# A change to a kernel

A Trainium2 kernel in Tile for eight cores. Each change is traced through the code before it is run; then its result is given, and at the end why.

## The inputs

From the reference program:

~~~python
kernel_name = 'mk_prb_d1_jaxref_r8_84eb24'
~~~

The reference program's inputs, by name, type and shape, before any split over the cores:

~~~text
L0_attn_hidden_states: bfloat16 [2, 1024, 256]
L0_attn_basis_q: bfloat16 [64, 256]
L0_attn_phase_q: bfloat16 [256, 64]
L0_attn_amp_q: bfloat16 [256, 64]
L0_attn_basis_k: bfloat16 [64, 256]
L0_attn_phase_k: bfloat16 [256, 64]
L0_attn_amp_k: bfloat16 [256, 64]
L0_attn_basis_v: bfloat16 [64, 256]
L0_attn_phase_v: bfloat16 [256, 64]
L0_attn_amp_v: bfloat16 [256, 64]
L0_attn_basis_o: bfloat16 [64, 256]
L0_attn_phase_o: bfloat16 [256, 64]
L0_attn_amp_o: bfloat16 [256, 64]
L0_ffn_w_norm: bfloat16 [256]
L0_ffn_w_router: bfloat16 [256, 32]
L0_ffn_w_gate: bfloat16 [32, 256, 176]
L0_ffn_w_up: bfloat16 [32, 256, 176]
L0_ffn_w_down: bfloat16 [32, 176, 256]
L0_ffn_sw_gate: bfloat16 [256, 704]
L0_ffn_sw_up: bfloat16 [256, 704]
L0_ffn_sw_down: bfloat16 [704, 256]
L0_ffn_w_shared_gate: bfloat16 [256, 1]
~~~

## The kernel

This version passes the check below.

~~~python
import numpy as np
import concourse.bass as bass
import concourse.tile as tile
from concourse import mybir
F32 = mybir.dt.float32
BF = mybir.dt.bfloat16
I32 = mybir.dt.int32
U32 = mybir.dt.uint32
ACT = mybir.ActivationFunctionType
ALU = mybir.AluOpType
AX = mybir.AxisListType
ET = mybir.EngineType
PSUM = bass.MemoryType.PSUM
DRAM = bass.MemoryType.DRAM
MAGIC = 12582912.0
H = 256
MAT = "qkvo"
def input_shard_spec():
    ep = ("core_a", "core_b", "hbm")
    return {
        "L0_ffn_w_gate": (ep, None, None),
        "L0_ffn_w_up": (ep, None, None),
        "L0_ffn_w_down": (ep, None, None),
    }
def _layout(parts):
    offs, n = {}, 0
    for name, w in parts:
        offs[name] = (n, w)
        n += w
    return offs, n
CB, NCB = _layout([("ident", 128), ("nident", 128), ("tris", 128), ("ones", 128), ("iota32", 32)])
CF, NCF = _layout([("iota16", 16), ("iota8", 8), ("tok", 16), ("mE", 32), ("mHi", 128), ("Esel", 4),
                   ("gE", 32), ("krow", 1), ("hm", 2)])
def _consts():
    p = np.arange(128)
    cb = np.zeros((128, NCB), np.float32)
    cf = np.zeros((128, NCF), np.float32)
    def put(a, lay, name, v):
        o, w = lay[name]
        a[:, o:o + w] = v
    put(cb, CB, "ident", np.eye(128))
    put(cb, CB, "nident", -np.eye(128))
    put(cb, CB, "tris", (p[:, None] < p[None, :]).astype(np.float32))
    put(cb, CB, "ones", 1.0)
    put(cb, CB, "iota32", np.arange(32)[None, :])
    put(cf, CF, "iota16", np.arange(16)[None, :])
    put(cf, CF, "iota8", np.arange(8)[None, :])
    cj = np.arange(16)
    put(cf, CF, "tok", (cj // 2 * 256 + cj % 2)[None, :] + 2 * p[:, None])
    e_of, hi_of = p // 16, p % 16
    col = np.arange(32)
    put(cf, CF, "mE", (e_of[:, None] == col[None, :] // 8).astype(np.float32))
    col = np.arange(128)
    put(cf, CF, "mHi", (hi_of[:, None] == col[None, :] // 8).astype(np.float32))
    put(cf, CF, "Esel", (e_of[:, None] == np.arange(4)[None, :]).astype(np.float32))
    e = np.arange(32)
    put(cf, CF, "gE", (e // 4 * 512 + e % 4)[None, :])
    put(cf, CF, "krow", (p % 32 == 16).astype(np.float32)[:, None])
    put(cf, CF, "hm", 0.25 * (p[:, None] // 32 % 2 == np.arange(2)[None, :]))
    return cb, cf
def kernel(tc, ins, outs):
    nc = tc.nc
    I = {k.replace("L0_ffn_", "").replace("L0_attn_", ""): v for k, v in ins.items()}
    out = outs[0]
    pid = nc.partition_id()
    cb_np, cf_np = _consts()
    import ml_dtypes
    cb_d = nc.inline_tensor(cb_np.astype(ml_dtypes.bfloat16), name="own_cb")
    cf_d = nc.inline_tensor(cf_np, name="own_cf")
    groups = [list(range(8))]
    xflat = I["hidden_states"].rearrange("b s h -> (b s) h")
    with (
        tc.tile_pool(name="w", bufs=1) as wp,
        tc.tile_pool(name="d", bufs=1, space=DRAM) as dp,
        tc.tile_pool(name="psS", bufs=2, space=PSUM) as psS,
        tc.tile_pool(name="psT", bufs=2, space=PSUM) as psT,
        tc.tile_pool(name="psV", bufs=1, space=PSUM) as psV,
        tc.tile_pool(name="psM", bufs=1, space=PSUM) as psM,
        tc.tile_pool(name="work", bufs=2) as wk,
        tc.manual_schedule(engines={ET.PE, ET.DVE, ET.Activation, ET.Pool}),
    ):
        def T(shape, dt, name):
            return wp.tile(shape, dt, name=name)
        xb = T([128, 4, 2, H], BF, "xb")
        ph = T([128, 4, 2, 64], BF, "ph")
        am = T([128, 4, 2, 64], BF, "am")
        bas = T([64, 4, H], BF, "bas")
        cb = T([128, NCB], BF, "cb")
        cf = T([128, NCF], F32, "cf")
        wn = T([128, 2], BF, "wn")
        wr = T([128, 2, 33], BF, "wr")
        swg = T([128, 2, 704], BF, "swg")
        swu = T([128, 2, 704], BF, "swu")
        swd = T([128, 6, H], BF, "swd")
        wg = T([128, 4, 2, 176], BF, "wg")
        wu = T([128, 4, 2, 176], BF, "wu")
        wd = T([88, 4, 2, H], BF, "wd")
        def ld_ph(eng, i):
            eng.dma_start(out=ph[:, i], in_=I[f"phase_{MAT[i]}"].rearrange("(a p) h -> p a h", p=128))
        def ld_am(eng, i):
            eng.dma_start(out=am[:, i], in_=I[f"amp_{MAT[i]}"].rearrange("(a p) h -> p a h", p=128))
        def ld_bas(eng, i):
            eng.dma_start(out=bas[:, i], in_=I[f"basis_{MAT[i]}"][:, :])
        dmy = T([128, 1], F32, "dmy")
        wt = T([64, 2, 16, 32], BF, "wt")
        Va = T([128, 8, 16, 17], BF, "Va")
        Mz = T([128, 2, 4, 2, 128], BF, "Mz")
        mh = T([128, 10], F32, "mh")
        nc.vector.memset(dmy[:], 0.0)
        nc.vector.memset(mh[:], -0.5)
        nc.vector.memset(wt[:], 0.0)
        nc.vector.memset(Va[:, :, :, 16:17], 1.0)
        nc.vector.memset(Mz[:], 0.0)
        ld_ph(nc.scalar, 1)
        ld_ph(nc.scalar, 0)
        nc.scalar.dma_start(out=cb[:], in_=cb_d[:, :])
        ld_am(nc.scalar, 1)
        ld_am(nc.scalar, 0)
        nc.scalar.activation(out=dmy[:], in_=dmy[:], func=ACT.Sin)
        base = (pid // 4) * 1024
        for i in range(4):
            row = base + ((pid + i) % 4) * 256
            nc.sync.dma_start(
                out=xb[:, i], in_=xflat[bass.ds(row, 256), :].rearrange("(p j) h -> p j h", j=2))
            if i == 0:
                ld_bas(nc.sync, 1)
            if i == 1:
                ld_bas(nc.sync, 0)
        nc.gpsimd.dma_start(out=cf[:], in_=cf_d[:, :])
        ld_ph(nc.sync, 2)
        ld_ph(nc.sync, 3)
        nc.sync.dma_start(out=wn[:], in_=I["w_norm"].rearrange("(a p) -> p a", p=128))
        nc.sync.dma_start(out=wr[:, :, 0:32], in_=I["w_router"].rearrange("(a p) e -> p a e", p=128))
        nc.sync.dma_start(out=wr[:, :, 32:33], in_=I["w_shared_gate"].rearrange("(a p) e -> p a e", p=128))
        ld_am(nc.sync, 2)
        ld_am(nc.sync, 3)
        ld_bas(nc.sync, 2)
        ld_bas(nc.sync, 3)
        for e in range(4):
            nc.sync.dma_start(out=wg[:, e], in_=I["w_gate"][e].rearrange("(a p) f -> p a f", p=128))
            nc.sync.dma_start(out=wu[:, e], in_=I["w_up"][e].rearrange("(a p) f -> p a f", p=128))
            nc.sync.dma_start(out=wd[:, e], in_=I["w_down"][e].rearrange("(f p) h -> p f h", p=88))
        nc.sync.dma_start(out=swg[:], in_=I["sw_gate"].rearrange("(a p) f -> p a f", p=128))
        nc.sync.dma_start(out=swu[:], in_=I["sw_up"].rearrange("(a p) f -> p a f", p=128))
        nc.sync.dma_start(out=swd[:, 0:5], in_=I["sw_down"][0:640].rearrange("(a p) h -> p a h", p=128))
        nc.sync.dma_start(out=swd[:64, 5], in_=I["sw_down"][640:704])
        def C(name, n=128):
            lay, t = (CB, cb) if name in CB else (CF, cf)
            o, w = lay[name]
            return t[:n, o:o + w]
        def pM(name):
            return psM.tile([128, 512], F32, tag="M", name=name)
        def pT(name):
            return psT.tile([128, 512], F32, tag="T", name=name)
        def pS(name):
            return psS.tile([128, 1024], F32, tag="S", name=name)
        y = T([128, 512], F32, "y")
        kk = T([128, 512], F32, "kk")
        sn = T([128, 512], F32, "sn")
        W = T([128, 4, 2, 64], BF, "W")
        def cos_a(i2):
            c = slice(i2 * 256, i2 * 256 + 256)
            src = ph[:, 2 * i2:2 * i2 + 2].rearrange("p a b c -> p (a b c)")
            nc.vector.tensor_scalar(out=y[:, c], in0=src, scalar1=float(1 / (2 * np.pi)), scalar2=0.25,
                                    op0=ALU.mult, op1=ALU.add)
            nc.vector.tensor_scalar(out=kk[:, c], in0=y[:, c], scalar1=MAGIC, scalar2=-MAGIC, op0=ALU.add, op1=ALU.add)
            nc.vector.tensor_tensor(out=y[:, c], in0=y[:, c], in1=kk[:, c], op=ALU.subtract)
            nc.scalar.activation(out=sn[:, c], in_=y[:, c], func=ACT.Sin, scale=6.283185)
        def cos_b(i2):
            c = slice(i2 * 256, i2 * 256 + 256)
            nc.vector.tensor_tensor(out=W[:, 2 * i2:2 * i2 + 2].rearrange("p a b c -> p (a b c)"), in0=sn[:, c],
                                    in1=am[:, 2 * i2:2 * i2 + 2].rearrange("p a b c -> p (a b c)"), op=ALU.mult)
        st = T([128, 8, 6], F32, "st")
        mv = T([128, 8, 2], F32, "mv")
        nmr = T([128, 8], F32, "nmr")
        def xstats(i):
            for t in (2 * i, 2 * i + 1):
                nc.vector.bn_stats(out=st[:, t], in_=xb[:, t // 2, t % 2])
            for t in (2 * i, 2 * i + 1):
                nc.vector.bn_aggr(out=mv[:, t], in_=st[:, t])
        vv = T([128, 10], F32, "vv")
        rr_ = T([128, 10], F32, "rr_")
        rstd = rr_[:, 2:10]
        s_own = rr_[:, 0:2]
        def xrstd(i0, i1):
            c = slice(2 * i0, 2 * i1)
            nc.vector.tensor_scalar(out=vv[:, 2 + 2 * i0:2 + 2 * i1], in0=mv[:, c, 1], scalar1=1e-5, scalar2=None,
                                    op0=ALU.add)
            lo_ = 2 + 2 * i0
            if i0 == 0:
                lo_ = 0
                nc.vector.tensor_scalar(out=vv[:, 0:2], in0=mv[:, 0:2, 1], scalar1=1.0 + 1e-6, scalar2=1e-11,
                                        op0=ALU.mult, op1=ALU.add)
            e = slice(lo_, 2 + 2 * i1)
            nc.gpsimd.tensor_tensor(out=rr_[:, e], in0=vv[:, e], in1=mh[:, e], op=ALU.pow)
        xn = T([128, 8, H], BF, "xn")
        xnT = T([128, 2, 1024], BF, "xnT")
        def xnorm(i):
            for t in (2 * i, 2 * i + 1):
                nc.vector.tensor_scalar(out=xn[:, t], in0=xb[:, t // 2, t % 2], scalar1=mv[:, t, 0:1],
                                        scalar2=rstd[:, t:t + 1], op0=ALU.subtract, op1=ALU.mult)
        def xnorm_act(i):
            c = slice(2 * i, 2 * i + 2)
            nc.vector.scalar_tensor_tensor(out=nmr[:, c], in0=mv[:, c, 0], scalar=-1.0, in1=rstd[:, c],
                                           op0=ALU.mult, op1=ALU.mult)
            for t in (2 * i, 2 * i + 1):
                nc.scalar.activation(out=xn[:, t], in_=xb[:, t // 2, t % 2], func=ACT.Identity,
                                     scale=rstd[:, t:t + 1], bias=nmr[:, t:t + 1])
        def xtr(i, eng):
            ps = pT("psx")
            psb = ps[:, 0:256].bitcast(BF).rearrange("p (a t q) -> p a t q", a=2, t=2)
            for a in range(2):
                for t in range(2):
                    nc.tensor.transpose(psb[:, a, t], xn[:, 2 * i + t, a * 128:(a + 1) * 128], C("ident"))
            o = xnT[:, :, i * 256:(i + 1) * 256].rearrange("p a (t q) -> p a t q", t=2)
            if eng == "v":
                nc.vector.tensor_copy(out=o, in_=psb)
            else:
                nc.scalar.copy(o, psb)
        MTg = T([128, 4, 2, 2, 128], BF, "MTg")
        MTvo = T([128, 2, 2, H], BF, "MTvo")
        wt2 = T([64, 2, H], BF, "wt2")
        def w_tr(i2):
            ps = pM("psw")
            psb = ps[:64, 0:256].bitcast(BF)
            for m in range(2):
                for a in range(2):
                    nc.tensor.transpose(psb[:, m * 256 + a * 128:m * 256 + (a + 1) * 128], W[:, 2 * i2 + m, a], C("ident"))
            if i2 == 0:
                nc.scalar.copy(wt[:, :, :, 0:16], psb.rearrange("p (m h d) -> p m h d", m=2, d=16))
            else:
                nc.scalar.copy(wt2[:].rearrange("p m h -> p (m h)"), psb)
        def mt_g(g, ps):
            for m in range(2):
                for a in range(2):
                    c = (2 * m + a) * 128
                    nc.tensor.matmul(ps[:, c:c + 128], lhsT=bas[:, m, a * 128:(a + 1) * 128],
                                     rhs=wt[:, m, 4 * g:4 * g + 4].rearrange("p h d -> p (h d)"), start=True, stop=True)
            nc.scalar.copy(MTg[:, g].rearrange("p m a c -> p (m a c)"), ps[:, 0:512])
        def mt_vo(m, ps):
            for a in range(2):
                nc.tensor.matmul(ps[:, a * 256:(a + 1) * 256], lhsT=bas[:, 2 + m, a * 128:(a + 1) * 128],
                                 rhs=wt2[:, m], start=True, stop=True)
            nc.scalar.copy(MTvo[:, m].rearrange("p a c -> p (a c)"), ps[:, 0:512])
        KT = T([128, 4, 1024], BF, "KT")
        QTm = T([128, 4, 2, 256], BF, "QTm")
        QAm = T([128, 4, 2, 256], BF, "QAm")
        def kproj(g, hf, ps, eng):
            for a in range(2):
                nc.tensor.matmul(ps[:, 0:512], lhsT=MTg[:, g, 1, a], rhs=xnT[:, a, hf * 512:(hf + 1) * 512],
                                 start=(a == 0), stop=(a == 1))
            o = KT[:, g, hf * 512:(hf + 1) * 512]
            if eng == "v":
                nc.vector.tensor_scalar(out=o, in0=ps[:, 0:512], scalar1=C("krow"), scalar2=None, op0=ALU.add)
            else:
                nc.scalar.activation(out=o, in_=ps[:, 0:512], func=ACT.Identity, bias=C("krow"))
        def qproj(g, ps):
            for a in range(2):
                nc.tensor.matmul(ps[:, 0:256], lhsT=MTg[:, g, 0, a], rhs=xnT[:, a, 0:256], start=(a == 0), stop=(a == 1))
            for sl in range(2):
                nc.scalar.activation(out=QTm[:, g, sl], in_=ps[:, 0:256], func=ACT.Copy, scale=C("hm")[:, sl:sl + 1])
        def vproj(t2, ps):
            for t in range(2):
                kt = 2 * t2 + t
                for a in range(2):
                    nc.tensor.matmul(ps[:, t * 256:(t + 1) * 256], lhsT=xnT[:, a, kt * 128:(kt + 1) * 128],
                                     rhs=MTvo[:, 0, a], start=(a == 0), stop=(a == 1))
            nc.scalar.copy(Va[:, 2 * t2:2 * t2 + 2, :, 0:16], ps[:, 0:512].rearrange("p (t h d) -> p t h d", t=2, d=16))
        cos_a(0)
        xstats(0)
        cos_b(0)
        w_tr(0)
        xstats(1)
        xrstd(0, 2)
        mt_g(0, pM("psm0"))
        xstats(2)
        xnorm(0)
        xtr(0, "s")
        xnorm_act(1)
        xstats(3)
        xrstd(2, 4)
        cos_a(1)
        xtr(1, "v")
        qproj(0, pM("psq"))
        kproj(0, 0, pS("psk"), "s")
        xnorm(2)
        xnorm_act(3)
        xtr(2, "v")
        cos_b(1)
        xtr(3, "v")
        kproj(0, 1, pS("psk"), "v")
        nc.scalar.activation(out=dmy[:], in_=dmy[:], func=ACT.Exp)
        xs = T([128, 2, H], BF, "xs")
        xT = T([128, 2, 256], BF, "xT")
        x2T = T([128, 2, 256], BF, "x2T")
        wnf = T([128, 2], F32, "wnf")
        wrf = T([128, 2, 33], F32, "wrf")
        whl = T([128, 2, 2, 33], BF, "whl")
        csum = T([128, 33], F32, "csum")
        nmean = T([128, 2], F32, "nmean")
        lg = T([128, 2, 33], F32, "lg")
        m8 = T([128, 2, 8], F32, "m8")
        i8 = T([128, 2, 8], U32, "i8")
        idxf = T([128, 2, 4], BF, "idxf")
        eq = T([128, 2, 4, 32], BF, "eq")
        mk = T([128, 2, 32], BF, "mk")
        mk2 = T([128, 2, 2, 32], BF, "mk2")
        amask = T([128, 8, 2, 32], BF, "amask")
        R = {}
        def rt_pool():
            nc.gpsimd.tensor_copy(out=wnf[:], in_=wn[:])
            for a in range(2):
                nc.gpsimd.tensor_scalar(out=wrf[:, a], in0=wr[:, a], scalar1=wnf[:, a:a + 1], scalar2=None, op0=ALU.mult)
            nc.gpsimd.tensor_copy(out=whl[:, 0], in_=wrf[:])
            nc.gpsimd.tensor_tensor(out=whl[:, 1], in0=wrf[:], in1=whl[:, 0], op=ALU.subtract)
            nc.gpsimd.tensor_scalar(out=nmean[:], in0=mv[:, 0:2, 0], scalar1=-1.0, scalar2=None, op0=ALU.mult)
        def rt_xT():
            ps = pM("psxT")
            psb = ps[:, 0:256].bitcast(BF).rearrange("p (a t q) -> p a t q", a=2, t=2)
            for a in range(2):
                for t in range(2):
                    nc.tensor.transpose(psb[:, a, t], xb[:, 0, t, a * 128:(a + 1) * 128], C("ident"))
            nc.scalar.copy(xT[:].rearrange("p a (t q) -> p a t q", t=2), psb)
        def rt_mm():
            ps = pM("psr")
            R["ps"] = ps
            k = 0
            for a in range(2):
                for hl in range(2):
                    nc.tensor.matmul(ps[:, 0:33], lhsT=C("ones"), rhs=whl[:, hl, a], start=(k == 0), stop=(k == 3))
                    k += 1
            for j in range(2):
                k = 0
                for a in range(2):
                    for hl in range(2):
                        nc.tensor.matmul(ps[:, 64 + j * 33:97 + j * 33], lhsT=xT[:, a, j * 128:(j + 1) * 128],
                                         rhs=whl[:, hl, a], start=(k == 0), stop=(k == 3))
                        k += 1
            nc.scalar.copy(csum[:], ps[:, 0:33])
        def rt_top():
            ps = R["ps"]
            for j in range(2):
                nc.vector.scalar_tensor_tensor(out=lg[:, j], in0=csum[:], scalar=nmean[:, j:j + 1],
                                               in1=ps[:, 64 + j * 33:97 + j * 33], op0=ALU.mult, op1=ALU.add)
                nc.vector.tensor_scalar(out=lg[:, j], in0=lg[:, j], scalar1=s_own[:, j:j + 1], scalar2=None, op0=ALU.mult)
                nc.vector.max(out=m8[:, j], in_=lg[:, j, 0:32])
                nc.vector.max_index(out=i8[:, j], in_max=m8[:, j], in_values=lg[:, j, 0:32])
            nc.vector.tensor_copy(out=idxf[:], in_=i8[:, :, 0:4])
            iota32b = C("iota32").unsqueeze(1).unsqueeze(1).to_broadcast([128, 2, 4, 32])
            nc.vector.tensor_tensor(out=eq[:], in0=idxf[:].unsqueeze(3).to_broadcast([128, 2, 4, 32]), in1=iota32b,
                                    op=ALU.is_equal)
            nc.vector.tensor_tensor(out=mk2[:], in0=eq[:, :, 0:2], in1=eq[:, :, 2:4], op=ALU.add)
            nc.vector.tensor_tensor(out=mk[:], in0=mk2[:, :, 0], in1=mk2[:, :, 1], op=ALU.add)
        def rt_bcast():
            with tc.collective(replica_groups=groups, shared_outs=[amask[:]], sems=1) as cc:
                (recv,) = cc.sems
                inc = cc.remote_dma_broadcast_einops(amask[:], mk[:], remote_sem=recv, repeat="R p j e -> S p R j e")
                cc.wait_inc(recv, inc, acquire=[amask[:]])
        nm0 = T([128, 2], F32, "nm0")
        zs = T([128, 2], F32, "zs")
        ex = T([128, 2, 33], F32, "ex")
        w4 = T([128, 2, 4], F32, "w4")
        rz = T([128, 2], F32, "rz")
        sg = T([128, 2], F32, "sg")
        def rt_w():
            nc.gpsimd.tensor_scalar(out=nm0[:], in0=m8[:, :, 0], scalar1=-1.0, scalar2=None, op0=ALU.mult)
            for j in range(2):
                nc.scalar.activation(out=ex[:, j, 0:32], in_=lg[:, j, 0:32], func=ACT.Exp, bias=nm0[:, j:j + 1],
                                     accum_out=zs[:, j:j + 1])
                nc.scalar.activation(out=w4[:, j], in_=m8[:, j, 0:4], func=ACT.Exp, bias=nm0[:, j:j + 1])
            nc.scalar.activation(out=sg[:], in_=lg[:, :, 32], func=ACT.Tanh, scale=0.5)
            nc.gpsimd.tensor_scalar(out=sg[:], in0=sg[:], scalar1=0.25, scalar2=0.25, op0=ALU.mult, op1=ALU.add)
        def rt_w2():
            nc.vector.reciprocal(out=rz[:], in_=zs[:])
            for j in range(2):
                nc.gpsimd.tensor_scalar(out=w4[:, j], in0=w4[:, j], scalar1=rz[:, j:j + 1], scalar2=0.5,
                                        op0=ALU.mult, op1=ALU.mult)
        def x2_a():
            for j in range(2):
                nc.vector.tensor_scalar(out=xs[:, j], in0=xb[:, 0, j], scalar1=mv[:, j, 0:1],
                                        scalar2=s_own[:, j:j + 1], op0=ALU.subtract, op1=ALU.mult)
        xtab = dp.tile([8, 128, 512], BF, name="xtab")
        def x2_bcast():
            with tc.collective(replica_groups=groups, shared_outs=[xtab[:]], sems=1) as cc:
                (recv,) = cc.sems
                inc = cc.remote_dma_broadcast_einops(xtab[:], xs[:].rearrange("p j h -> p (j h)"), remote_sem=recv,
                                                     repeat="R p f -> S R p f")
                cc.wait_inc(recv, inc, acquire=[xtab[:]])
        def x2_b():
            ps = pM("psx2")
            psb = ps[:, 0:256].bitcast(BF).rearrange("p (a t q) -> p a t q", a=2, t=2)
            for a in range(2):
                for t in range(2):
                    nc.tensor.transpose(psb[:, a, t], xs[:, t, a * 128:(a + 1) * 128], C("ident"))
            for a in range(2):
                nc.scalar.activation(out=x2T[:, a].rearrange("p (t q) -> p t q", t=2), in_=psb[:, a],
                                     func=ACT.Copy, scale=wnf[:, a:a + 1])
        pos = T([128, 8, 2, 32], F32, "pos")
        pm = T([128, 16, 4], F32, "pm")
        hi = T([128, 16, 4], F32, "hi")
        lo = T([128, 16, 4], F32, "lo")
        A = T([128, 16, 4, 16], F32, "A")
        B = T([128, 16, 4, 8], F32, "B")
        idx = T([128, 4], I32, "idx")
        xg = T([128, 4, H], BF, "xg")
        pid_p = nc.gpsimd.partition_id()
        def po_mm():
            ps = pM("psp")
            R["psp"] = ps
            n = 0
            for j in range(2):
                nc.tensor.matmul(ps[:, 0:256], lhsT=C("tris"), rhs=amask[:, :, j], start=(j == 0), stop=False)
            for c in range(7):
                for j in range(2):
                    n += 1
                    nc.tensor.matmul(ps[:, (c + 1) * 32:256], lhsT=C("ones"),
                                     rhs=amask[:, c, j].unsqueeze(1).to_broadcast([128, 7 - c, 32]),
                                     start=False, stop=(n == 14))
            psv = ps[:, 0:256].rearrange("p (c e) -> p c e", c=8)
            nc.scalar.copy(pos[:, :, 0], psv)
        def po_pool():
            nc.gpsimd.tensor_tensor(out=pos[:, :, 1], in0=pos[:, :, 0], in1=amask[:, :, 0], op=ALU.add)
            posl = pos[:].rearrange("p c j e -> p (c j) e")[:, :, bass.ds(pid_p * 4, 4)]
            mskl = amask[:].rearrange("p c j e -> p (c j) e")[:, :, bass.ds(pid_p * 4, 4)]
            nc.gpsimd.tensor_scalar(out=pm[:], in0=mskl, scalar1=-8192.0, scalar2=8192.0, op0=ALU.mult, op1=ALU.add)
            nc.gpsimd.tensor_tensor(out=pm[:], in0=pm[:], in1=posl, op=ALU.add)
            nc.gpsimd.tensor_scalar(out=hi[:], in0=pm[:], scalar1=0.125, scalar2=-0.4375, op0=ALU.mult, op1=ALU.add)
            nc.gpsimd.tensor_scalar(out=hi[:], in0=hi[:], scalar1=MAGIC, scalar2=None, op0=ALU.add)
            nc.gpsimd.tensor_scalar(out=hi[:], in0=hi[:], scalar1=-MAGIC, scalar2=None, op0=ALU.add)
            nc.gpsimd.tensor_scalar(out=lo[:], in0=hi[:], scalar1=-8.0, scalar2=None, op0=ALU.mult)
            nc.gpsimd.tensor_tensor(out=lo[:], in0=lo[:], in1=pm[:], op=ALU.add)
        def po_AB():
            nc.vector.tensor_tensor(
                out=B[:].rearrange("p c e h -> p (c e) h"),
                in0=lo[:].rearrange("p c e -> p (c e)").unsqueeze(2).to_broadcast([128, 64, 8]),
                in1=C("iota8").unsqueeze(1).to_broadcast([128, 64, 8]), op=ALU.is_equal)
            nc.gpsimd.tensor_tensor(
                out=B[:].rearrange("p c e h -> p c (e h)"), in0=B[:].rearrange("p c e h -> p c (e h)"),
                in1=C("tok").unsqueeze(2).to_broadcast([128, 16, 32]), op=ALU.mult)
            nc.vector.tensor_tensor(
                out=A[:].rearrange("p c e h -> p (c e) h"),
                in0=hi[:].rearrange("p c e -> p (c e)").unsqueeze(2).to_broadcast([128, 64, 16]),
                in1=C("iota16").unsqueeze(1).to_broadcast([128, 64, 16]), op=ALU.is_equal)
        o1 = T([64, 4, 8], F32, "o1")
        o2 = T([64, 8], F32, "o2")
        o3 = T([64, 16, 8], F32, "o3")
        def po_list():
            ps = pM("psi")
            R["psi"] = ps
            for c in range(16):
                nc.tensor.matmul(ps[:64, 0:32], lhsT=A[:, c].rearrange("p e h -> p (e h)"),
                                 rhs=B[:, c].rearrange("p e h -> p (e h)"), start=(c == 0), stop=(c == 15))
        def po_list2():
            ps = R["psi"]
            nc.vector.tensor_tensor(out=o1[:].rearrange("p e l -> p (e l)"), in0=ps[:64, 0:32], in1=C("mE", 64), op=ALU.mult)
            nc.vector.tensor_reduce(out=o2[:], in_=o1[:].rearrange("p e l -> p l e"), axis=AX.X, op=ALU.add)
            nc.vector.tensor_tensor(out=o3[:], in0=o2[:].unsqueeze(1).to_broadcast([64, 16, 8]),
                                    in1=C("mHi", 64).rearrange("p (a b) -> p a b", b=8), op=ALU.mult)
        def po_list3():
            ps = R["psi"]
            nc.tensor.matmul(ps[:, 64:68], lhsT=o3[:].rearrange("p a b -> p (a b)"), rhs=C("Esel", 64), start=True, stop=True)
            nc.vector.tensor_copy(out=idx[:], in_=ps[:, 64:68])
            for e in range(4):
                nc.gpsimd.indirect_dma_start(
                    out=xg[:, e], out_offset=None, in_=xtab[:].rearrange("c p (j h) -> (c p j) h", j=2),
                    in_offset=bass.IndirectOffsetOnAxis(ap=idx[:, e:e + 1], axis=0))
        Rw = T([128, 2, 32], F32, "Rw")
        R2 = T([128, 2, 32], F32, "R2")
        eqR = T([128, 2, 4, 32], F32, "eqR")
        rows = T([128, 2, 4], F32, "rows")
        vld = T([128, 2, 4], F32, "vld")
        rowi = T([128, 2, 4], I32, "rowi")
        def own_a():
            pos_own = pos[:].rearrange("p c j e -> p c (j e)")[:, bass.ds(pid_p, 1)]
            nc.gpsimd.tensor_scalar(out=Rw[:].rearrange("p j e -> p (j e)").unsqueeze(1), in0=pos_own, scalar1=127.5,
                                    scalar2=8192.0, op0=ALU.is_gt, op1=ALU.mult)
            nc.gpsimd.tensor_scalar(out=R2[:].rearrange("p j e -> p (j e)").unsqueeze(1), in0=pos_own, scalar1=4.0,
                                    scalar2=None, op0=ALU.mult)
            nc.gpsimd.tensor_tensor(out=Rw[:], in0=Rw[:], in1=R2[:], op=ALU.add)
            nc.gpsimd.tensor_tensor(out=Rw[:], in0=Rw[:], in1=C("gE").unsqueeze(1).to_broadcast([128, 2, 32]), op=ALU.add)
            for j in range(2):
                nc.gpsimd.tensor_tensor(out=eqR[:, j], in0=eq[:, j], in1=Rw[:, j].unsqueeze(1).to_broadcast([128, 4, 32]),
                                        op=ALU.mult)
        def own_b():
            nc.vector.tensor_reduce(out=rows[:], in_=eqR[:], axis=AX.X, op=ALU.add)
            nc.gpsimd.tensor_scalar(out=vld[:], in0=rows[:], scalar1=4095.5, scalar2=None, op0=ALU.is_lt)
            nc.gpsimd.tensor_tensor(out=w4[:], in0=w4[:], in1=vld[:], op=ALU.mult)
            nc.gpsimd.tensor_scalar(out=rows[:], in0=rows[:], scalar1=4095.0, scalar2=None, op0=ALU.min)
            nc.gpsimd.tensor_copy(out=rowi[:], in_=rows[:])
        dg = T([128, 2, 4, 128], BF, "dg")
        def own_c():
            for j in range(2):
                for kq in range(4):
                    nc.gpsimd.tensor_scalar(out=dg[:, j, kq], in0=C("ident"), scalar1=w4[:, j, kq:kq + 1], scalar2=None,
                                            op0=ALU.mult)
        xgT = T([128, 2, 4, 128], BF, "xgT")
        hT = T([88, 4, 2, 128], BF, "hT")
        Y = T([128, 4, H], BF, "Y")
        th = T([88, 4, 256], F32, "th")
        def ff_tr(a):
            ps = pM("psg")
            psb = ps[:, 0:256].bitcast(BF).rearrange("p (e q) -> p e q", e=4)
            for e in range(4):
                nc.tensor.transpose(psb[:, e], xg[:, e, a * 128:(a + 1) * 128], C("ident"))
            nc.scalar.activation(out=xgT[:, a], in_=psb, func=ACT.Copy, scale=wnf[:, a:a + 1])
        def ff_up(e):
            ps = pM("pse")
            R["pse"] = ps
            psq = ps[:].rearrange("p (u f q) -> p u f q", u=2, f=2)
            for u, wt_ in enumerate((wg, wu)):
                for f in range(2):
                    for a in range(2):
                        nc.tensor.matmul(psq[:88, u, f], lhsT=wt_[:, e, a, f * 88:f * 88 + 88], rhs=xgT[:, a, e],
                                         start=(a == 0), stop=(a == 1))
            nc.scalar.activation(out=th[:, e], in_=ps[:88, 0:256], func=ACT.Tanh, scale=0.5)
        def ff_act(e):
            ps = R["pse"]
            nc.vector.scalar_tensor_tensor(out=th[:, e], in0=th[:, e], scalar=1.0, in1=ps[:88, 0:256],
                                           op0=ALU.add, op1=ALU.mult)
            nc.vector.tensor_tensor(out=hT[:, e].rearrange("p f q -> p (f q)"), in0=th[:, e], in1=ps[:88, 256:512],
                                    op=ALU.mult)
        def ff_dn(e2):
            ps = pM("psy")
            for ee in range(2):
                e = e2 * 2 + ee
                for f in range(2):
                    nc.tensor.matmul(ps[:, ee * 256:(ee + 1) * 256], lhsT=hT[:, e, f], rhs=wd[:, e, f],
                                     start=(f == 0), stop=(f == 1))
            nc.scalar.copy(Y[:, 2 * e2:2 * e2 + 2].rearrange("p e h -> p (e h)"), ps[:])
        ytab = dp.tile([8, 128, 1024], BF, name="ytab")
        yk = T([128, 2, 4, H], BF, "yk")
        def ff_bcast():
            with tc.collective(replica_groups=groups, shared_outs=[ytab[:]], sems=1) as cc:
                (recv,) = cc.sems
                inc = cc.remote_dma_broadcast_einops(ytab[:], Y[:].rearrange("p e h -> p (e h)"), remote_sem=recv,
                                                     repeat="R p f -> S R p f")
                cc.wait_inc(recv, inc, acquire=[ytab[:]])
            ytf = ytab[:].rearrange("c p (e h) -> (c p e) h", e=4)
            for j in range(2):
                for kq in range(4):
                    nc.gpsimd.indirect_dma_start(
                        out=yk[:, j, kq], out_offset=None, in_=ytf,
                        in_offset=bass.IndirectOffsetOnAxis(ap=rowi[:, j, kq:kq + 1], axis=0))
        hs_ = T([128, 6, 256], BF, "hs")
        acc = T([128, 2, H], F32, "acc")
        xx = T([128, 2, H], F32, "xx")
        def sh_up(f):
            fn = 128 if f < 5 else 64
            ps = pM("pssh")
            R["pssh"] = ps
            for u, wt_ in enumerate((swg, swu)):
                for a in range(2):
                    nc.tensor.matmul(ps[:fn, u * 256:(u + 1) * 256], lhsT=wt_[:, a, f * 128:f * 128 + fn], rhs=x2T[:, a],
                                     start=(a == 0), stop=(a == 1))
            tt = wk.tile([128, 256], F32, tag="tt", name="tt")
            R["tt"] = tt
            nc.scalar.activation(out=tt[:fn], in_=ps[:fn, 0:256], func=ACT.Tanh, scale=0.5)
        def sh_act(f):
            fn = 128 if f < 5 else 64
            ps, tt = R["pssh"], R["tt"]
            nc.vector.scalar_tensor_tensor(out=tt[:fn], in0=tt[:fn], scalar=1.0, in1=ps[:fn, 0:256],
                                           op0=ALU.add, op1=ALU.mult)
            nc.vector.tensor_tensor(out=hs_[:fn, f], in0=tt[:fn], in1=ps[:fn, 256:512], op=ALU.mult)
        def sh_dn():
            nc.gpsimd.tensor_tensor(out=xx[:], in0=xb[:, 0], in1=xn[:, 0:2], op=ALU.add)
            ps = pM("psd")
            R["psd"] = ps
            for j in range(2):
                for f in range(6):
                    fn = 128 if f < 5 else 64
                    nc.tensor.matmul(ps[:, j * 256:(j + 1) * 256], lhsT=hs_[:fn, f, j * 128:(j + 1) * 128],
                                     rhs=swd[:fn, f], start=(f == 0), stop=(f == 5))
        def sh_acc():
            ps = R["psd"]
            for j in range(2):
                nc.vector.scalar_tensor_tensor(out=acc[:, j], in0=ps[:, j * 256:(j + 1) * 256], scalar=sg[:, j:j + 1],
                                               in1=xx[:, j], op0=ALU.mult, op1=ALU.add)
        attn = T([128, 2, H], BF, "attn")
        rd = T([128, 2, 16], F32, "rd")
        aT = T([128, 2, 256], BF, "aT")
        PTs, PVs = {}, {}
        def head(i):
            g, r = divmod(i, 4)
            sl, up = divmod(r, 2)
            return g, sl, up, 4 * g + 2 * up + sl
        def a_S(i, qt):
            g, sl, up, h = head(i)
            r = slice(64 * up, 64 * up + 64)
            ps = pS("pss")
            for hf in range(2):
                nc.tensor.matmul(ps[:, hf * 512:(hf + 1) * 512], lhsT=QTm[r, g, sl, qt * 128:(qt + 1) * 128],
                                 rhs=KT[r, g, hf * 512:(hf + 1) * 512], start=True, stop=True)
                yield
            c = 64 * up + 32 * sl + 16
            nc.vector.tensor_reduce(out=Mz[:, qt, g, sl, c:c + 1], in_=ps[:], axis=AX.X, op=ALU.max)
        def a_QA(m):
            g, sl = divmod(m, 2)
            ps = pM("psqa")
            nc.tensor.matmul(ps[:, 0:256], lhsT=C("ident"), rhs=QTm[:, g, sl], start=True, stop=False)
            for qt in range(2):
                nc.tensor.matmul(ps[:, qt * 128:(qt + 1) * 128], lhsT=Mz[:, qt, g, sl], rhs=C("nident"), start=False,
                                 stop=(qt == 1))
            nc.scalar.copy(QAm[:, g, sl], ps[:, 0:256])
        def a_T(i, half):
            g, sl, up, h = head(i)
            r = slice(64 * up, 64 * up + 64)
            if half == 0:
                PTs[i] = wk.tile([128, 8, 256], BF, tag="PT", name="PT", bufs=3)
            PT = PTs[i]
            for t2 in (2 * half, 2 * half + 1):
                ps = pT("pst")
                for t in range(2):
                    kt = 2 * t2 + t
                    nc.tensor.matmul(ps[:, t * 256:(t + 1) * 256], lhsT=KT[r, g, kt * 128:(kt + 1) * 128],
                                     rhs=QAm[r, g, sl], start=True, stop=True)
                nc.scalar.activation(out=PT[:, 2 * t2:2 * t2 + 2].rearrange("p t q -> p (t q)"), in_=ps[:], func=ACT.Exp)
                yield
        def a_PV(i, qt):
            g, sl, up, h = head(i)
            if i % 8 == 0 and qt == 0:
                PVs[0] = psV.tile([128, 8, 2, 17], F32, tag="V", name="pv")
            pv, PT = PVs[0], PTs[i]
            for kt in range(8):
                nc.tensor.matmul(pv[:, h % 8, qt], lhsT=PT[:, kt, qt * 128:(qt + 1) * 128], rhs=Va[:, kt, h],
                                 start=(kt == 0), stop=(kt == 7))
            if i % 8 == 7 and qt == 1:
                b = h // 8
                nc.vector.reciprocal(out=rd[:, :, b * 8:(b + 1) * 8], in_=pv[:, :, :, 16].rearrange("p h q -> p q h"))
                for q in range(2):
                    nc.vector.tensor_tensor(
                        out=attn[:, q, b * 128:(b + 1) * 128].rearrange("p (h d) -> p h d", d=16),
                        in0=pv[:, :, q, 0:16],
                        in1=rd[:, q, b * 8:(b + 1) * 8].unsqueeze(2).to_broadcast([128, 8, 16]), op=ALU.mult)
        def a_tr(b):
            ps = pM("psat")
            psb = ps[:, 0:128].bitcast(BF)
            for t in range(2):
                nc.tensor.transpose(psb[:, t * 128:(t + 1) * 128], attn[:, t, b * 128:(b + 1) * 128], C("ident"))
            nc.scalar.copy(aT[:, b], psb)
        fill = {}
        def at(hs, *fns):
            fill.setdefault(hs, []).extend(fns)
        NH = 16
        LT = 6
        LV = 10
        for m in range(8):
            at(4 * m + 5, lambda m=m: a_QA(m))
        at(0, rt_pool, rt_xT, x2_a)
        at(1, rt_mm, x2_bcast)
        at(2, rt_top, rt_bcast)
        at(3, rt_w, lambda: w_tr(1))
        at(4, lambda: mt_g(1, pT("psm")), lambda: mt_vo(0, pT("psm")), rt_w2)
        at(5, lambda: kproj(1, 0, pM("psk"), "s"))
        at(6, lambda: kproj(1, 1, pM("psk"), "s"))
        at(7, lambda: qproj(1, pM("psq")), lambda: vproj(0, pM("psv")))
        at(8, lambda: vproj(1, pM("psv")), lambda: vproj(2, pM("psv")))
        at(9, lambda: vproj(3, pM("psv")))
        at(10, lambda: mt_g(2, pM("psm")), po_mm, po_pool)
        at(11, lambda: kproj(2, 0, pM("psk"), "s"))
        at(12, lambda: kproj(2, 1, pM("psk"), "s"), po_AB)
        at(13, lambda: qproj(2, pM("psq")), po_list)
        at(14, po_list2)
        at(15, po_list3, own_a)
        at(16, lambda: mt_g(3, pM("psm")))
        at(17, lambda: kproj(3, 0, pM("psk"), "s"))
        at(18, lambda: kproj(3, 1, pM("psk"), "s"), own_b)
        at(19, lambda: qproj(3, pM("psq")), own_c)
        at(20, lambda: ff_tr(0))
        at(21, lambda: ff_tr(1))
        at(22, lambda: ff_up(0))
        at(23, lambda: ff_act(0), lambda: ff_up(1))
        at(24, lambda: ff_act(1), lambda: ff_up(2))
        at(25, lambda: ff_act(2))
        at(26, lambda: ff_up(3))
        at(27, lambda: ff_act(3), lambda: ff_dn(0))
        at(28, lambda: ff_dn(1), ff_bcast)
        at(30, x2_b, lambda: mt_vo(1, pM("psm")))
        for f in range(6):
            at(31 + f, lambda f=f: sh_up(f))
            at(32 + f, lambda f=f: sh_act(f))
        at(38, sh_dn)
        at(39, sh_acc, lambda: a_tr(0))
        for hs in range(2 * NH + LV):
            s, half = divmod(hs, 2)
            gs = []
            if s < NH:
                gs.append(a_S(s, half))
            if 0 <= hs - LT < 2 * NH:
                gs.append(a_T(*divmod(hs - LT, 2)))
            for _ in range(3):
                for x in gs:
                    next(x, None)
            if 0 <= hs - LV < 2 * NH:
                a_PV(*divmod(hs - LV, 2))
            for fn in fill.get(hs, []):
                fn()
        fin = T([128, 2, H], BF, "fin")
        every = T([128, 8, 2, H], BF, "every")
        ps = pS("psf")
        for j in range(2):
            for kq in range(4):
                nc.tensor.matmul(ps[:, j * 512:j * 512 + 256], lhsT=dg[:, j, kq], rhs=yk[:, j, kq], start=(kq == 0),
                                 stop=False)
        a_tr(1)
        for j in range(2):
            for a in range(2):
                nc.tensor.matmul(ps[:, j * 512:j * 512 + 256], lhsT=aT[:, a, j * 128:(j + 1) * 128],
                                 rhs=MTvo[:, 1, a], start=False, stop=(a == 1))
            nc.vector.tensor_tensor(out=fin[:, j], in0=ps[:, j * 512:j * 512 + 256], in1=acc[:, j], op=ALU.add)
        with tc.collective(replica_groups=groups, shared_outs=[every[:]], sems=1) as cc:
            (recv,) = cc.sems
            inc = cc.remote_dma_broadcast_einops(every[:], fin[:], remote_sem=recv, repeat="R p j h -> S p R j h")
            cc.wait_inc(recv, inc, acquire=[every[:]])
        of = out[:, :, :].rearrange("b (c p j) h -> p (b c) (j h)", p=128, j=2)
        ev = every[:].rearrange("p c j h -> p c (j h)")
        nc.sync.dma_start(out=of[:, 0:4], in_=ev[:, 0:4])
        nc.scalar.dma_start(out=of[:, 4:8], in_=ev[:, 4:8])
~~~

## The check

Each version is built for the chip and then run in the instruction-level simulator with its race detector on. The run must end, and the outputs must be finite and agree with the reference within bounds. A version can fail by a data race, a semaphore race, a deadlock, NaN or inf, wrong values, a read of memory that it has not written, or a refusal by the build. The simulator fills memory that was never written with NaN and refuses most reads of bytes that still belong to an earlier tile. Tile gives a tile its slot at its first write; tiles of one tag take their slots in the order in which the code first writes them, while other ready work may be reordered; a deadlock over slots is found when the kernel is built.

## Change 1, to the kernel above

~~~diff
--- before.py
+++ after.py
@@ -114,24 +114,22 @@
         ld_ph(nc.scalar, 1)
         ld_ph(nc.scalar, 0)
         nc.scalar.dma_start(out=cb[:], in_=cb_d[:, :])
-        ld_am(nc.scalar, 1)
-        ld_am(nc.scalar, 0)
+        ld_bas(nc.scalar, 1)
+        ld_bas(nc.scalar, 0)
         nc.scalar.activation(out=dmy[:], in_=dmy[:], func=ACT.Sin)
         base = (pid // 4) * 1024
         for i in range(4):
             row = base + ((pid + i) % 4) * 256
             nc.sync.dma_start(
                 out=xb[:, i], in_=xflat[bass.ds(row, 256), :].rearrange("(p j) h -> p j h", j=2))
-            if i == 0:
-                ld_bas(nc.sync, 1)
-            if i == 1:
-                ld_bas(nc.sync, 0)
+        ld_am(nc.gpsimd, 1)
+        ld_am(nc.gpsimd, 0)
         nc.gpsimd.dma_start(out=cf[:], in_=cf_d[:, :])
+        nc.gpsimd.dma_start(out=wn[:], in_=I["w_norm"].rearrange("(a p) -> p a", p=128))
+        nc.gpsimd.dma_start(out=wr[:, :, 0:32], in_=I["w_router"].rearrange("(a p) e -> p a e", p=128))
+        nc.gpsimd.dma_start(out=wr[:, :, 32:33], in_=I["w_shared_gate"].rearrange("(a p) e -> p a e", p=128))
         ld_ph(nc.sync, 2)
         ld_ph(nc.sync, 3)
-        nc.sync.dma_start(out=wn[:], in_=I["w_norm"].rearrange("(a p) -> p a", p=128))
-        nc.sync.dma_start(out=wr[:, :, 0:32], in_=I["w_router"].rearrange("(a p) e -> p a e", p=128))
-        nc.sync.dma_start(out=wr[:, :, 32:33], in_=I["w_shared_gate"].rearrange("(a p) e -> p a e", p=128))
         ld_am(nc.sync, 2)
         ld_am(nc.sync, 3)
         ld_bas(nc.sync, 2)
@@ -182,30 +180,27 @@
         rr_ = T([128, 10], F32, "rr_")
         rstd = rr_[:, 2:10]
         s_own = rr_[:, 0:2]
-        def xrstd(i0, i1):
-            c = slice(2 * i0, 2 * i1)
-            nc.vector.tensor_scalar(out=vv[:, 2 + 2 * i0:2 + 2 * i1], in0=mv[:, c, 1], scalar1=1e-5, scalar2=None,
-                                    op0=ALU.add)
-            lo_ = 2 + 2 * i0
-            if i0 == 0:
-                lo_ = 0
-                nc.vector.tensor_scalar(out=vv[:, 0:2], in0=mv[:, 0:2, 1], scalar1=1.0 + 1e-6, scalar2=1e-11,
-                                        op0=ALU.mult, op1=ALU.add)
-            e = slice(lo_, 2 + 2 * i1)
+        def xrstd(i):
+            c = slice(2 * i, 2 * i + 2)
+            e = slice(2 + 2 * i, 4 + 2 * i)
+            nc.vector.tensor_scalar(out=vv[:, e], in0=mv[:, c, 1], scalar1=1e-5, scalar2=None, op0=ALU.add)
             nc.gpsimd.tensor_tensor(out=rr_[:, e], in0=vv[:, e], in1=mh[:, e], op=ALU.pow)
+        def x2scale():
+            nc.vector.tensor_scalar(out=vv[:, 0:2], in0=mv[:, 0:2, 1], scalar1=1.0 + 1e-6, scalar2=1e-11,
+                                    op0=ALU.mult, op1=ALU.add)
+            nc.gpsimd.tensor_tensor(out=rr_[:, 0:2], in0=vv[:, 0:2], in1=mh[:, 0:2], op=ALU.pow)
         xn = T([128, 8, H], BF, "xn")
         xnT = T([128, 2, 1024], BF, "xnT")
-        def xnorm(i):
-            for t in (2 * i, 2 * i + 1):
+        def xnorm(i, ts=(0, 1)):
+            for t in ts:
+                t += 2 * i
                 nc.vector.tensor_scalar(out=xn[:, t], in0=xb[:, t // 2, t % 2], scalar1=mv[:, t, 0:1],
                                         scalar2=rstd[:, t:t + 1], op0=ALU.subtract, op1=ALU.mult)
-        def xnorm_act(i):
-            c = slice(2 * i, 2 * i + 2)
-            nc.vector.scalar_tensor_tensor(out=nmr[:, c], in0=mv[:, c, 0], scalar=-1.0, in1=rstd[:, c],
+        def xnorm_act(t):
+            nc.vector.scalar_tensor_tensor(out=nmr[:, t:t + 1], in0=mv[:, t:t + 1, 0], scalar=-1.0, in1=rstd[:, t:t + 1],
                                            op0=ALU.mult, op1=ALU.mult)
-            for t in (2 * i, 2 * i + 1):
-                nc.scalar.activation(out=xn[:, t], in_=xb[:, t // 2, t % 2], func=ACT.Identity,
-                                     scale=rstd[:, t:t + 1], bias=nmr[:, t:t + 1])
+            nc.scalar.activation(out=xn[:, t], in_=xb[:, t // 2, t % 2], func=ACT.Identity,
+                                 scale=rstd[:, t:t + 1], bias=nmr[:, t:t + 1])
         def xtr(i, eng):
             ps = pT("psx")
             psb = ps[:, 0:256].bitcast(BF).rearrange("p (a t q) -> p a t q", a=2, t=2)
@@ -266,30 +261,38 @@
                     nc.tensor.matmul(ps[:, t * 256:(t + 1) * 256], lhsT=xnT[:, a, kt * 128:(kt + 1) * 128],
                                      rhs=MTvo[:, 0, a], start=(a == 0), stop=(a == 1))
             nc.scalar.copy(Va[:, 2 * t2:2 * t2 + 2, :, 0:16], ps[:, 0:512].rearrange("p (t h d) -> p t h d", t=2, d=16))
-        cos_a(0)
-        xstats(0)
-        cos_b(0)
-        w_tr(0)
-        xstats(1)
-        xrstd(0, 2)
-        mt_g(0, pM("psm0"))
-        xstats(2)
-        xnorm(0)
-        xtr(0, "s")
-        xnorm_act(1)
-        xstats(3)
-        xrstd(2, 4)
-        cos_a(1)
-        xtr(1, "v")
-        qproj(0, pM("psq"))
-        kproj(0, 0, pS("psk"), "s")
-        xnorm(2)
-        xnorm_act(3)
-        xtr(2, "v")
-        cos_b(1)
-        xtr(3, "v")
-        kproj(0, 1, pS("psk"), "v")
-        nc.scalar.activation(out=dmy[:], in_=dmy[:], func=ACT.Exp)
+        def prologue():
+            cos_a(0)
+            xstats(0)
+            xrstd(0)
+            cos_b(0)
+            w_tr(0)
+            xstats(1)
+            xrstd(1)
+            x2scale()
+            mt_g(0, pM("psm0"))
+            xnorm(0)
+            rt_pool()
+            rt_xT()
+            xtr(0, "s")
+            xstats(2)
+            xrstd(2)
+            xnorm(1)
+            xtr(1, "s")
+            xstats(3)
+            xrstd(3)
+            rt_mm()
+            qproj(0, pS("psq"))
+            xnorm(2)
+            kproj(0, 0, pS("psk"), "s")
+            xtr(2, "s")
+            xnorm(3, (0,))
+            xnorm_act(7)
+            cos_a(1)
+            xtr(3, "v")
+            kproj(0, 1, pS("psk"), "v")
+            cos_b(1)
+            nc.scalar.activation(out=dmy[:], in_=dmy[:], func=ACT.Exp)
         xs = T([128, 2, H], BF, "xs")
         xT = T([128, 2, 256], BF, "xT")
         x2T = T([128, 2, 256], BF, "x2T")
@@ -308,14 +311,14 @@
         amask = T([128, 8, 2, 32], BF, "amask")
         R = {}
         def rt_pool():
+            nc.gpsimd.tensor_scalar(out=nmean[:], in0=mv[:, 0:2, 0], scalar1=-1.0, scalar2=None, op0=ALU.mult)
             nc.gpsimd.tensor_copy(out=wnf[:], in_=wn[:])
             for a in range(2):
                 nc.gpsimd.tensor_scalar(out=wrf[:, a], in0=wr[:, a], scalar1=wnf[:, a:a + 1], scalar2=None, op0=ALU.mult)
             nc.gpsimd.tensor_copy(out=whl[:, 0], in_=wrf[:])
             nc.gpsimd.tensor_tensor(out=whl[:, 1], in0=wrf[:], in1=whl[:, 0], op=ALU.subtract)
-            nc.gpsimd.tensor_scalar(out=nmean[:], in0=mv[:, 0:2, 0], scalar1=-1.0, scalar2=None, op0=ALU.mult)
         def rt_xT():
-            ps = pM("psxT")
+            ps = pT("psxT")
             psb = ps[:, 0:256].bitcast(BF).rearrange("p (a t q) -> p a t q", a=2, t=2)
             for a in range(2):
                 for t in range(2):
@@ -339,11 +342,15 @@
             nc.scalar.copy(csum[:], ps[:, 0:33])
         def rt_top():
             ps = R["ps"]
-            for j in range(2):
+            J = range(2)
+            for j in J:
                 nc.vector.scalar_tensor_tensor(out=lg[:, j], in0=csum[:], scalar=nmean[:, j:j + 1],
                                                in1=ps[:, 64 + j * 33:97 + j * 33], op0=ALU.mult, op1=ALU.add)
+            for j in J:
                 nc.vector.tensor_scalar(out=lg[:, j], in0=lg[:, j], scalar1=s_own[:, j:j + 1], scalar2=None, op0=ALU.mult)
+            for j in J:
                 nc.vector.max(out=m8[:, j], in_=lg[:, j, 0:32])
+            for j in J:
                 nc.vector.max_index(out=i8[:, j], in_max=m8[:, j], in_values=lg[:, j, 0:32])
             nc.vector.tensor_copy(out=idxf[:], in_=i8[:, :, 0:4])
             iota32b = C("iota32").unsqueeze(1).unsqueeze(1).to_broadcast([128, 2, 4, 32])
@@ -546,7 +553,7 @@
         xx = T([128, 2, H], F32, "xx")
         def sh_up(f):
             fn = 128 if f < 5 else 64
-            ps = pM("pssh")
+            ps = pS("pssh")
             R["pssh"] = ps
             for u, wt_ in enumerate((swg, swu)):
                 for a in range(2):
@@ -637,51 +644,58 @@
             for t in range(2):
                 nc.tensor.transpose(psb[:, t * 128:(t + 1) * 128], attn[:, t, b * 128:(b + 1) * 128], C("ident"))
             nc.scalar.copy(aT[:, b], psb)
-        fill = {}
-        def at(hs, *fns):
-            fill.setdefault(hs, []).extend(fns)
+        pre_, post_ = {}, {}
+        def pre(hs, *fns):
+            pre_.setdefault(hs, []).extend(fns)
+        def post(hs, *fns):
+            post_.setdefault(hs, []).extend(fns)
         NH = 16
-        LT = 6
-        LV = 10
+        LT = 10
+        LV = 13
+        prologue()
         for m in range(8):
-            at(4 * m + 5, lambda m=m: a_QA(m))
-        at(0, rt_pool, rt_xT, x2_a)
-        at(1, rt_mm, x2_bcast)
-        at(2, rt_top, rt_bcast)
-        at(3, rt_w, lambda: w_tr(1))
-        at(4, lambda: mt_g(1, pT("psm")), lambda: mt_vo(0, pT("psm")), rt_w2)
-        at(5, lambda: kproj(1, 0, pM("psk"), "s"))
-        at(6, lambda: kproj(1, 1, pM("psk"), "s"))
-        at(7, lambda: qproj(1, pM("psq")), lambda: vproj(0, pM("psv")))
-        at(8, lambda: vproj(1, pM("psv")), lambda: vproj(2, pM("psv")))
-        at(9, lambda: vproj(3, pM("psv")))
-        at(10, lambda: mt_g(2, pM("psm")), po_mm, po_pool)
-        at(11, lambda: kproj(2, 0, pM("psk"), "s"))
-        at(12, lambda: kproj(2, 1, pM("psk"), "s"), po_AB)
-        at(13, lambda: qproj(2, pM("psq")), po_list)
-        at(14, po_list2)
-        at(15, po_list3, own_a)
-        at(16, lambda: mt_g(3, pM("psm")))
-        at(17, lambda: kproj(3, 0, pM("psk"), "s"))
-        at(18, lambda: kproj(3, 1, pM("psk"), "s"), own_b)
-        at(19, lambda: qproj(3, pM("psq")), own_c)
-        at(20, lambda: ff_tr(0))
-        at(21, lambda: ff_tr(1))
-        at(22, lambda: ff_up(0))
-        at(23, lambda: ff_act(0), lambda: ff_up(1))
-        at(24, lambda: ff_act(1), lambda: ff_up(2))
-        at(25, lambda: ff_act(2))
-        at(26, lambda: ff_up(3))
-        at(27, lambda: ff_act(3), lambda: ff_dn(0))
-        at(28, lambda: ff_dn(1), ff_bcast)
-        at(30, x2_b, lambda: mt_vo(1, pM("psm")))
+            post(4 * m + 6, lambda m=m: a_QA(m))
+        post(0, rt_top, rt_bcast, lambda: w_tr(1))
+        post(1, x2_a, lambda: mt_g(1, pT("psm")), rt_w, lambda: mt_vo(0, pT("psm")), rt_w2)
+        post(2, lambda: kproj(1, 0, pT("psk"), "s"), lambda: kproj(1, 1, pT("psk"), "s"))
+        post(3, lambda: qproj(1, pT("psq")), po_mm, po_pool, x2_bcast)
+        post(4, lambda: vproj(0, pT("psv")), lambda: vproj(1, pT("psv")))
+        post(5, lambda: vproj(2, pT("psv")), lambda: vproj(3, pT("psv")))
+        post(6, lambda: mt_g(2, pT("psm")))
+        pre(7, po_AB)
+        post(7, lambda: kproj(2, 0, pT("psk"), "s"), lambda: kproj(2, 1, pT("psk"), "s"))
+        post(8, lambda: qproj(2, pT("psq")), lambda: mt_g(3, pT("psm")))
+        post(10, po_list)
+        pre(11, po_list2)
+        post(11, po_list3, own_a)
+        post(12, lambda: kproj(3, 0, pM("psk"), "s"))
+        post(13, lambda: kproj(3, 1, pM("psk"), "s"))
+        pre(14, own_b)
+        post(15, lambda: qproj(3, pM("psq")), own_c)
+        post(16, lambda: ff_tr(0))
+        post(17, lambda: ff_tr(1))
+        post(19, lambda: ff_up(0))
+        pre(20, lambda: ff_act(0))
+        post(20, lambda: ff_up(1))
+        pre(21, lambda: ff_act(1))
+        post(21, lambda: ff_up(2))
+        pre(22, lambda: ff_act(2))
+        post(23, lambda: ff_up(3))
+        pre(24, lambda: ff_act(3))
+        post(24, lambda: ff_dn(0))
+        post(25, lambda: ff_dn(1), ff_bcast)
+        post(27, x2_b)
+        post(28, lambda: mt_vo(1, pM("psm")))
         for f in range(6):
-            at(31 + f, lambda f=f: sh_up(f))
-            at(32 + f, lambda f=f: sh_act(f))
-        at(38, sh_dn)
-        at(39, sh_acc, lambda: a_tr(0))
+            post(32 + f, lambda f=f: sh_up(f))
+            pre(33 + f, lambda f=f: sh_act(f))
+        post(39, sh_dn)
+        pre(40, sh_acc)
+        post(40, lambda: a_tr(0))
         for hs in range(2 * NH + LV):
             s, half = divmod(hs, 2)
+            for fn in pre_.get(hs, []):
+                fn()
             gs = []
             if s < NH:
                 gs.append(a_S(s, half))
@@ -692,7 +706,7 @@
                     next(x, None)
             if 0 <= hs - LV < 2 * NH:
                 a_PV(*divmod(hs - LV, 2))
-            for fn in fill.get(hs, []):
+            for fn in post_.get(hs, []):
                 fn()
         fin = T([128, 2, H], BF, "fin")
         every = T([128, 8, 2, H], BF, "every")
~~~

### Trace

1. Hunks in order.
 - Loads: `am` 0/1, `wn`, `wr` move to the gpsimd queue and `bas` 0/1 to scalar.
 - `xrstd(i)` covers one pair; new `x2scale` writes `rr_[:, 0:2]`. `xnorm` takes `ts`, and `xnorm_act` takes one tile index.
 - Straight-line start code becomes `prologue()`, which now holds `rt_pool`, `rt_xT`, `rt_mm`.
 - `rt_pool` computes `nmean` first. `rt_xT` moves to tag T. `rt_top` is split into loops.
 - `sh_up` moves to tag S.
 - `at` becomes `pre`/`post`, with LT=10, LV=13 and a new timetable. `x2_bcast` now follows `rt_bcast`.

2. Loads. Is a moved DMA illegal on its new queue? `am`, `wn`, `wr` go to SWDGE; `bas` goes from one HWDGE issuer to another. The Trainium skill (DMA page) ties transposes to HWDGE, and casts and accumulates to SWDGE; these are plain copies. The same BF tiles were loaded on sync, where a cast is impossible, so dtypes match. `wr[:, :, 32:33]` has 2-byte runs, 256 of them, far below a ring limit. Each destination is still written in full: `wr` columns 0:32 and 32:33, `am` indices 0 to 3, `bas` 0 to 3.

3. Names in `prologue()`. It calls `rt_pool`, `rt_xT`, `rt_mm`, defined below it. The call `prologue()` stands after `NH`, `LT`, `LV`, where `R`, `whl`, `xT`, `csum` all exist. The closures resolve.

4. Statistics. `xrstd(0)` has e = 2:4 and c = 0:2; `xrstd(3)` has e = 8:10 and c = 6:8. The four calls fill 2:10, and `x2scale` fills 0:2 after `xstats(0)`. `mh` is 10 wide and memset. First readers: `xnorm(0)` follows `xrstd(0)`; `rt_top` and `x2_a` read `s_own` after the prologue. All bytes have a writer first.

5. Normalised tiles. `xnorm(0..2)` give t = 0 to 5; `xnorm(3, (0,))` gives t = 6; `xnorm_act(7)` gives t = 7. In the last, `mv[:, 7:8, 0]` is [128,1], matching `nmr[:, 7:8]`. `xtr(3)` comes after both. `kproj(0, 0)` reads `xnT` columns 0:512 after `xtr(0)` and `xtr(1)`; `kproj(0, 1)` reads 512:1024 after `xtr(2)` and `xtr(3)`; `qproj(0)` reads 0:256 and uses `MTg[:, 0]` from `mt_g(0)`. Covered.

6. `cos_b(1)` now comes last but one in the prologue, after `cos_a(1)`. `w_tr(1)` at post 0 reads `W[:, 2:4]`, and `mt_vo(0)` at post 1 reads `wt2`. Order holds.

7. Tag M has one slot; does a long-lived tile span a later first write, which could be a cycle under manual order?
 - `psr`: written by `rt_mm`, last read by `rt_top` in post 0. Between them are `qproj` and `kproj` on S, `xtr` on T, `a_S` on S. `w_tr(1)` takes M after `rt_top` in the same list.
 - `psi`: post 10 to post 11. `a_QA(1)` is registered at 4·1+6 = 10 before `po_list`, so it runs first. At 11 only `po_list2`, S and T tiles, then `po_list3`; the next M tile is `kproj(3, 0)` at 12.
 - `pse`: post 19 to pre 20, 20 to 21, 21 to 22, 23 to 24. `a_QA` falls at 18, 22, 26; the one at 22 runs post, after `ff_act(2)` in pre.
 - `psd`: post 39 to pre 40; `a_tr(0)` is post 40.
 No M tile is opened while an older one still has a reader to come.

8. Tag S, two slots of two banks. Prologue users are read by ACT or DVE at once. `a_S` runs for s < 16, so its last is hs 31. `sh_up` runs at 32 to 37, each read by `sh_act` one trip later in pre. `psf` comes after all. The [128,1024] tile holds `ps[:, 0:512]` in one bank. Bank sum is unchanged: 4+2+1+1 = 8.

9. Tag T gains `rt_xT`, `kproj`, `qproj`, `vproj`, `mt_g`; each tile is [128,512] and evacuated in the same function. `a_T` starts at hs 10. Nothing is held.

10. Attention lags. Head i: `a_S` at 2i, 2i+1; `a_T` at 2i+10, 2i+11; `a_PV` at 2i+13, 2i+14.
 - PT with 3 slots: head 0 is read until 14, head 1 starts at 12, head 2 at 14, head 3 at 16. Three are live at most, and head 3 finds head 0 done.
 - `a_QA(m)` serves heads 2m and 2m+1, whose maxima finish at 4m+3; it runs at 4m+6, and `a_T` reads from 4m+10. For m=7: 31, 34, 38.
 - `pv`: heads 0 to 7 finish at 28, head 8 opens at 29. Head 15 ends at hs 44, and `range(45)` reaches it. `rd` and `attn` for b=0 exist before `a_tr(0)` at 40.

11. Projections against first use. Group 1 starts at hs 8: K at 2, Q at 3. Group 2 at hs 16: K at 7, Q at 8. Group 3 at hs 24: K at 12 and 13, Q at 15, with `mt_g(3)` at 8. `vproj` ends at 5, before `a_PV` at 13.

12. Router and experts. `po_mm` at 3 follows `rt_bcast` at 0. `po_pool` 3, `po_AB` 7, `po_list` 10 follow in sequence. `own_a` 11 precedes `own_b` 14, which needs `w4` from `rt_w2` at 1, then `own_c` 15. `ff_tr` at 16 and 17 follows the gathers at 11. `ff_dn(0)` at 24 has hT 0 and 1; `ff_dn(1)` at 25 has 2 and 3.

13. Swapped collectives. Does anything read `xtab` or `xs` early? `x2_a` at 1, `x2_bcast` at 3, first gather at 11, behind `acquire=[xtab[:]]`. Each block gets its own `recv`, and every core runs one order. A Pool wait for `amask` at post 0 needs only the peers' `mk`, which DVE makes without later Pool work; `nmean`, `whl` and `rr_[:, 0:2]` precede that wait. No circular wait is visible. The ready signals inside `tc.collective` are not printed; nothing is claimed of them.

14. `rt_top` split: lg, scale, max, index stay in dependency order for each j, the halves are disjoint, and Tile supplies the semaphores for same-engine read-after-write hazards, which the Trainium skill (VectorE page) says the DRAIN does not cover.

15. Weighing. No fault was found. The riskiest new access is the `psr` tile, held from the prologue into post 0 in the single M slot; it is closed by `post(0, rt_top, rt_bcast, lambda: w_tr(1))`, which reads it before the next M tile. Residual doubt lies in the reordered collectives. The forecast is a pass.

Verdict before the run: it passes the check (chance of passing: 85 in 100).

### Result

The version passed the check.

## Why change 1 passed

A near version deadlocked:

~~~text
concourse.bass_interp.DeadlockException: Deadlock detected!
Tile psqa_596 (needed by I-597, InstMatmult from kernel.py::606) is waiting for a slot of tag 'M' of pool 'psM' (bufs=1); all of that tag's slots are held by psi_563.
If the tiles on a line above must be live at the same time, raise bufs= for their tag or give some of them another tag.
Core 0, ins I-598, InstMatmult from kernel.py::608 deadlocked waiting for instruction I-597, InstMatmult from kernel.py::606 to start in instruction I-598
Core 0, ins I-599, InstMatmult from kernel.py::608 deadlocked waiting for instruction I-597, InstMatmult from kernel.py::606 to start in instruction I-599
[cut]
~~~

From that version to this one:

~~~diff
--- before.py
+++ after.py
@@ -666,6 +666,6 @@
         post(7, lambda: kproj(2, 0, pT("psk"), "s"), lambda: kproj(2, 1, pT("psk"), "s"))
         post(8, lambda: qproj(2, pT("psq")), lambda: mt_g(3, pT("psm")))
-        post(9, po_list)
-        pre(10, po_list2)
+        post(10, po_list)
+        pre(11, po_list2)
         post(11, po_list3, own_a)
         post(12, lambda: kproj(3, 0, pM("psk"), "s"))
~~~

The tightest place is `psi` in the one slot of tag M (`psM`, `bufs=1`). `po_list` opens it, `po_list2` reads it, and `po_list3` writes `ps[:, 64:68]` and copies that to `idx`. So it holds the slot until `post(11, po_list3, own_a)`.

`a_QA(1)` also takes an M tile and is registered at 4·1+6 = 10. In the near version `post(9, po_list)` opened `psi` first, so `psqa` at trip 10 had to wait for its release. That release needs the `po_list3` matmul, which stands after `a_QA(1)` in PE's order, since `tc.manual_schedule` lists `ET.PE`. The message names this pair: `psqa_596` waits, `psi_563` holds.

Here `post(10, po_list)` stands after the loop that registers `a_QA`, so at trip 10 `psqa` is written and copied out before `psi` is opened. At 11 only `po_list2` and `po_list3` use M, and `kproj(3, 0, pM("psk"), "s")` follows at 12. The rule comes from the code and the message: in a one-slot tag, no work that a tile's release needs may stand behind the next tile's first write on an in-order engine.

The kernel before the change had the same shape: `po_list` at 13 after `a_QA(2)`, `po_list3` at 15, next `a_QA` at 17.

On a chip. No chip run of this version is shown, and a pass in the simulator leaves that open.

The trace in hindsight. The forecast was right. Step 7 decided it: `a_QA(1)` "is registered at 4·1+6 = 10 before `po_list`, so it runs first", with no other M tile until `kproj(3, 0)` at 12.

Step 13 is false in "A Pool wait for `amask` at post 0": `cc.wait_inc` by default executes nothing and holds no engine; this core's later accesses to `amask` wait. Its conclusion survives.

Step 2 is false in "The same BF tiles were loaded on sync" as far as `am` 0 and 1 go: before the change `ld_am(nc.scalar, 1)` and `ld_am(nc.scalar, 0)` loaded them. That queue is HWDGE as well, where a cast is equally impossible, so the conclusion holds.

Recounting the rest found no other error: PT lives at most three heads, `pv` ends at 28 and reopens at 29, and the banks sum to 8.

Step 13 left the ready signals unseen; the pass settles the doubt about reordered collectives for the simulator only. Step 15 names `psr` as riskiest, while the near run broke on `psi`.

To carry over. When work is retimed under manual order with a one-slot PSUM tag, list for each tile its first write and its last access, later matmuls into it included, and check that no other tile of the tag, periodic ones such as `a_QA` too, is first written between them. Within one trip the `pre` list runs before the `post` list, and inside each list registration order decides.
